# Gated sequence-mixing layer followed by a top-8 mixture-of-experts feed-forward layer

A Trainium2 kernel in raw Bass, and a series of changes to it. Each change is traced through the code, then its result is given.

Each engine runs its own instruction stream through `walk`, and semaphores alone order the engines and the DMAs. For each of the four chunks, `att` produces routed rows in `hl`, and gpsimd scatters them by `idx` into the DRAM buffer `xs[h_]` of the chunk's part. In `step`, sync loads slots into the ring `xg`, the tensor engine transposes them and runs the up and down matmuls, the scalar engine applies `Silu`, and the scalar and vector engines copy results to `ysb`, which sync stores to `ys[h_]`. In `comb`, gpsimd gathers eight rows per token from `ys[h_]` into a two-slot ring `yg`. The vector engine weighs and sums them, adds `res`, and hands `ot` to sync for the store.

## The inputs

The reference program's inputs, by name, type and shape:

~~~text
L0_attn_x: float32 [4, 512, 128]
L0_attn_norm_w: float32 [128]
L0_attn_in_w: float32 [512, 128]
L0_attn_in_b: float32 [512]
L0_attn_dwa_k: float32 [256, 1, 4]
L0_attn_dwa_b: float32 [256]
L0_attn_A: float32 [256, 16]
L0_attn_Bm: float32 [16, 256]
L0_attn_sym_k: float32 [256, 1, 9]
L0_attn_sym_b: float32 [256]
L0_attn_pw_w: float32 [256, 256]
L0_attn_pw_b: float32 [256]
L0_attn_ha_w: float32 [128, 256]
L0_attn_ha_b: float32 [128]
L0_attn_hb_w: float32 [128, 256]
L0_attn_hb_b: float32 [128]
L0_attn_fuse_w: float32 [256, 256]
L0_attn_fuse_b: float32 [256]
L0_attn_out_w: float32 [128, 256]
L0_attn_out_b: float32 [128]
L0_ffn_router_w: float32 [160, 128]
L0_ffn_expert_bias: float32 [160]
L0_ffn_w_gate: float32 [160, 64, 128]
L0_ffn_w_down: float32 [160, 128, 64]
L0_ffn_w_gate_shared: float32 [64, 128]
L0_ffn_w_down_shared: float32 [128, 64]
L0_c: float32 [4, 128]
L0_wmod: float32 [128, 768]
~~~

## The kernel

This version passes the check below. Parts that the changes do not touch are left out, as marked.

~~~python
from contextlib import ExitStack
import concourse.bass as bass
from concourse import mybir
F32 = mybir.dt.float32
F16 = mybir.dt.float16
I32 = mybir.dt.int32
U32 = mybir.dt.uint32
ALU = mybir.AluOpType
ACT = mybir.ActivationFunctionType
AX = mybir.AxisListType
P = 128
B, L, D = 4, 512, 128
DI = 2 * D
ML = DI // P
DS, DC = 16, 4
KS = 9
PADL = KS // 2
NT = L // P
E, TOPK, INTER = 160, 8, 64
ROUTED_SCALE = 2.5
PAIRS = E // 2
WS = 16.0
ES = 64.0
GROUPS = ((0,), (1, 2), (3,))
PARTS = len(GROUPS)
PART = [h for h, g in enumerate(GROUPS) for _ in g]
PLACE = [i for g in GROUPS for i, _ in enumerate(g)]
ENDS = [g[-1] for g in GROUPS]
T0 = 64
GP = 4
SLOTS = 2 * GP * T0
STATIC = PAIRS // GP
OPAGES = [len(g) * L * TOPK // T0 for g in GROUPS]
OVER = [n // (2 * GP) for n in OPAGES]
STEPS = [STATIC + n for n in OVER]
G0 = [sum(STEPS[:h]) for h in range(PARTS)]
O0 = [sum(OVER[:h]) for h in range(PARTS)]
XOV = E * T0
XROWS = [n * SLOTS for n in STEPS]
BIG = 32768.0
TBL = [sum(11 if len(g) > 1 else 7 for g in GROUPS[:h]) for h in range(PARTS + 1)]
XRING = 4
GRING = 2
FLIGHT = 3
WCOLS = 1024
PIECES = PAIRS * P // WCOLS
ZCOLS = 4096
ZEROS = [n * 2 * D // P // ZCOLS for n in XROWS]
SYMQ = 3
SPLIT = (6, 3)
NEWTON = 12
MAGIC = float(3 * 2 ** 22)
BITS = 1597463007.0
V = {}
_at = 0
for _n, _w in (("norm_w", 1), ("in_b", 4), ("dwa_b", ML), ("sym_b", ML), ("pw_b", ML),
               ("ha_b", 1), ("hb_b", 1), ("dwa_k", ML * DC), ("sym_k", ML * KS), ("A", ML * DS), ("BmT", ML * DS),
               ("cT", B), ("jcol", 1), ("phalf", 1), ("iota", E)):
    V[_n] = (_at, _w)
    _at += _w
NV = _at
M = {}
# ... lines 63 to 67 left out
NM = _at
C = {}
# ... lines 70 to 73 left out
NCST = _at
# ... lines 75 to 110 left out
    def early(n):
        nonlocal ahead
        for i in range(ahead, ahead + n):
            step(0, i)
        ahead += n
# ... lines 116 to 194 left out
def build(nc, x, vecs, mats, wmod_d, outT_d, consts, rows, frow_d, symT, rsgT, sdT, idf_c, wg_d, wd_d, out):
    xs = [nc.dram_tensor(f"xs{h}", (XROWS[h], 2 * D), F16, kind="Internal").ap() for h in range(PARTS)]
    ys = [nc.dram_tensor(f"ys{h}", (XROWS[h], D), I32, kind="Internal").ap() for h in range(PARTS)]
    with ExitStack() as ctx:
        def sb(name, shape, dt=F32):
            return ctx.enter_context(nc.sbuf_tensor(name, shape, dt))
        def sem(name):
            return ctx.enter_context(nc.semaphore(name))
        bank = [ctx.enter_context(nc.psum_tensor(f"bank{i}", [P, 512], F32)) for i in range(8)]
# ... lines 204 to 294 left out
        def v(name, i=0, n=1):
            at = V[name][0] + i
            return vec[:, at:at + n]
        def m(name, i=0, n=None):
            at, w = M[name]
            return mat[:, at + i:at + (w if n is None else i + n)]
        def k(name, rows=P):
            at, w = C[name]
            return cst[0:rows, at:at + w]
        ebias, outb = brow[0:64, 0:E], brow[0:64, E:E + D]
        s = {n: sem(n) for n in (
            "ld_vec ld_wmod ld_mat ld_outT ld_cst ld_rows ld_frow ld_sym ld_rsg ld_sd ld_idf ld_wd w_hi w_lo pool_zero x_in0 x_in1 x_in2 x_in3 "
            "zeroed0 zeroed1 zeroed2 zset pads wz_zero one_set bd_zero scb_set mod_ps mod_half mod_set wo_set "
            "ak_set fold1 fold1_sb jb_set fold2 fold2_sb fold3 fold3_sb cols_set wk_ps rout_set wa_hi wa_lo rows_ps rows_hi rows_lo "
            "wb_ps wb_set sc_ps sc_hi sc_lo nws_set winf_set win_hi win_lo sym_set wc_hi wc_lo rr_set table_set "
            "stats aggr nb_set t1_set newton h_set hn_set sq_set u_set base_set sdg_set hr_hi hr_lo hnT_ps hnT_set conv_ps s_set gate_ps gate_set "
            "y_ps gy_set o_ps x2_set stats2 aggr2 nb2_set t2_set hm_set h2_set hl_hi hl_lo h2T_ps h2T_set lg_ps pr_set sh_ps ss_set "
            "mx_set rp_set mask_set rk_ps rank_read pg past_set kx_set idx_set wk_set sm_set rs_set "
            "wt_set sd_ps t3_set one_e init_set state "
            "tbl tbl_ps tbl_ps2 tab_set sel_set "
            "tr_ps xT_set up_ps g_set gm_set dn_ps y_set y1_set st_y0 st_y1 scat0 scat1 scat2 "
            "gath0 gath1 gath2 yw comb_read z_set ot_set out_st0 out_st1"
        ).split()}
        s |= {f"ld_wg{i}": sem(f"ld_wg{i}") for i in range(PIECES // 2)}
        ld_x = [sem(f"ld_x{i}") for i in range(XRING)]
        ov = out.rearrange("b (n p) d -> (b n) p d", p=P)
        def bc(ap, n):
            return ap.rearrange("p (t o) -> p t o", o=1).broadcast_to([P, ap.shape[1], n])
        def over(ap, n):
            return ap.rearrange("p (o e) -> p o e", o=1).broadcast_to([P, n, ap.shape[1]])
        def modr(c, j, n=NT):
            return mod[:, c:c + 1, j * D:(j + 1) * D].broadcast_to([P, n, D])
        def row(c, j):
            return mod[:, c, j * D:(j + 1) * D]
        def nth(c, what):
            return {"rstd": 2 if c else 0, "rms": 1 + 2 * c, "rstd2": 9 if c == B - 1 else 4 + 2 * c}[what]
        def landed(g, ring):
            return 16 * (g // ring + 1)
        def of_flight(n, i):
            return 16 * len(range(i, n, FLIGHT))
        def nothing(*_):
            return None
        def on_act(h_, n):
            return h_ == 0 and n < STATIC
        block = ctx.enter_context(nc.Block())
        @block.sync
        def _(sp):
            sp.dma_start(vec[:], vecs).then_inc(s["ld_vec"], 16)
            xv = x.rearrange("b (n p) d -> b p n d", p=P)
            def load_chunk(c):
                sp.dma_start(res[:, c * NT:(c + 1) * NT], xv[c]).then_inc(s[f"x_in{c}"], 16)
            load_chunk(0)
            sp.dma_start(wmod, wmod_d).then_inc(s["ld_wmod"], 16)
            sp.dma_start(mat[:, 0:NM], mats).then_inc(s["ld_mat"], 16)
            sp.dma_start(symr, symT.broadcast_to([P, KS * DI])).then_inc(s["ld_sym"], 16)
            sp.dma_start(idf[:], idf_c).then_inc(s["ld_idf"], 16)
            sp.dma_start(cst[:], consts).then_inc(s["ld_cst"], 16)
            sp.dma_start(outT[:], outT_d.rearrange("p (m d) -> p m d", m=ML)).then_inc(s["ld_outT"], 16)
            sp.dma_start(brow[:], rows.broadcast_to([P, E + D])).then_inc(s["ld_rows"], 16)
            sp.dma_start(frow, frow_d).then_inc(s["ld_frow"], 16)
            load_chunk(1)
            sp.dma_start(rsg[:], rsgT).then_inc(s["ld_rsg"], 16)
            sp.dma_start(sdf[:], sdT).then_inc(s["ld_sd"], 16)
            load_chunk(2)
            load_chunk(3)
            for i in range(PIECES):
                sp.dma_start(wd[:, i * WCOLS:(i + 1) * WCOLS], wg_d[:, i * WCOLS:(i + 1) * WCOLS]).then_inc(s[f"ld_wg{i // 2}"], 16)
            def clear(h_):
                of = xs[h_].rearrange("(p r) d -> p (r d)", p=P)
                for q in range(ZEROS[h_]):
                    sp.dma_start(of[:, q * ZCOLS:(q + 1) * ZCOLS], zero).then_inc(s[f"zeroed{h_}"], 16)
            sp.wait_ge(s["zset"], 1)
            clear(0)
            for i in range(PIECES):
                sp.wait_ge(s["w_lo"], i + 1)
                sp.dma_start(wd[:, i * WCOLS:(i + 1) * WCOLS], wd_d[:, i * WCOLS:(i + 1) * WCOLS]).then_inc(s["ld_wd"], 16)
                if i == 5:
                    clear(1)
            clear(2)
            def load(h_, i):
                g = G0[h_] + i
                r = g % XRING
                if g >= XRING:
                    sp.wait_ge(s["tr_ps"], g - XRING + 1)
                sp.dma_start(xg[r], xs[h_][i * SLOTS:(i + 1) * SLOTS].rearrange("(q p) d -> p q d", p=P))\
                    .then_inc(ld_x[r], 16)
            def store(h_, i):
                g = G0[h_] + i
                sp.wait_ge(s["y_set"], g + 1)
                if i >= STATIC:
                    sp.wait_ge(s["y1_set"], O0[h_] + i - STATIC + 1)
                p_ = P if i < STATIC else T0
                sp.dma_start(ys[h_][i * SLOTS:(i + 1) * SLOTS].rearrange("(q p) d -> p q d", p=p_),
                             ysb[g % 2][0:p_, 0:SLOTS // p_].bitcast(I32)).then_inc(s[f"st_y{g % 2}"], 16)
            def step(h_, i):
                if i == 0:
                    for q in range(FLIGHT):
                        sp.wait_ge(s[f"scat{q}"], of_flight((ENDS[h_] + 1) * NT * TOPK, q))
                    if h_ == 0:
                        sp.wait_ge(s["wb_set"], 1)
                    for n in range(3):
                        load(h_, n)
                if i + 3 < STEPS[h_]:
                    load(h_, i + 3)
                if i >= 2:
                    store(h_, i - 2)
            def comb(n):
                sp.wait_ge(s["ot_set"], n + 1)
                sp.dma_start(ov[n], ot[n % 2][:]).then_inc(s[f"out_st{n % 2}"], 16)
            walk(nothing, nothing, nothing, nothing, step, comb)
            for i in range(2):
                sp.wait_ge(s[f"out_st{i}"], 16 * B * NT // 2)
        @block.gpsimd
        def _(pool):
            g = nc.gpsimd
            for i in range(2):
                g.memset(hnT[i][:, :, 0:PADL], 0.0).then_inc(s["pads"], 1)
                g.memset(hnT[i][:, :, PADL + L:], 0.0).then_inc(s["pads"], 1)
            def setup(n):
                if n == 0:
                    g.memset(ones_e[:], 1.0).then_inc(s["one_e"], 1)
                    pool.wait_ge(s["pool_zero"], 1)
                    for i in (4, 36):
                        g.memset(one64[:, i:i + 1], 1.0).then_inc(s["one_set"], 1)
                    pool.wait_ge(s["ld_vec"], 16)
                    for mm in range(ML):
                        for q in range(DC):
                            g.tensor_scalar(ak[:, mm, 32 * q:32 * q + DS], v("A", mm * DS, DS),
                                            v("dwa_k", mm * DC + q), None, ALU.mult)
                            g.tensor_copy(bm4[:, mm, 32 * q:32 * q + DS], v("BmT", mm * DS, DS))
                        for q in (0, 32):
                            g.tensor_scalar(scol[:, mm, q:q + KS], v("sym_k", mm * KS, KS), v("in_b", ML + mm), None,
                                            ALU.mult)
                            g.tensor_copy(scol[:, mm, q + KS:q + KS + 1], v("sym_b", mm))
                        last = g.tensor_copy(a1[:, mm, 32:32 + DS], v("A", mm * DS, DS))
                    last.then_inc(s["ak_set"], 1)
            def att(c, n):
                if n == "page":
                    h_ = PART[c]
                    if PLACE[c] == 0:
                        pool.wait_ge(s[f"zeroed{h_}"], 16 * ZEROS[h_])
                    pool.wait_ge(s["hl_lo"], c + 1)
                    for t in (2, 3, 0, 1):
                        if t % 2 == 0:
                            pool.wait_ge(s["idx_set"], 2 * c + 2 - t // 2)
                        for q in range(TOPK):
                            n_ = (c * NT + (2, 3, 0, 1).index(t)) * TOPK + q
                            if n_ >= FLIGHT:
                                pool.wait_ge(s[f"scat{n_ % FLIGHT}"], of_flight(n_, n_ % FLIGHT))
                            g.indirect_dma_start(xs[h_], bass.IndirectOffsetOnAxis(ap=idx[:, c * NT + t, q:q + 1], axis=0),
                                                 hl[c % 2][:, t, :], None).then_inc(s[f"scat{n_ % FLIGHT}"], 16)
            def comb(n):
                h_ = PART[n // NT]
                if n % NT == 0 and PLACE[n // NT] == 0:
                    last = G0[h_] + STEPS[h_] - 1
                    for q in (last - 1, last):
                        pool.wait_ge(s[f"st_y{q % 2}"], landed(q, 2))
                if n == 0:
                    for i in range(PARTS):
                        pool.wait_ge(s[f"zeroed{i}"], 16 * ZEROS[i])
                if n >= GRING:
                    pool.wait_ge(s["comb_read"], n - GRING + 1)
                for q in range(TOPK):
                    n_ = n * TOPK + q
                    if n_ >= FLIGHT:
                        pool.wait_ge(s[f"gath{n_ % FLIGHT}"], of_flight(n_, n_ % FLIGHT))
                    g.indirect_dma_start(yg[n % GRING][:, q, :].bitcast(I32), None, ys[h_],
                                         bass.IndirectOffsetOnAxis(ap=idx[:, n, q:q + 1], axis=0))\
                        .then_inc(s[f"gath{n_ % FLIGHT}"], 16)
            walk(setup, att, nothing, nothing, nothing, comb)
        @block.scalar
        def _(act):
            a = nc.scalar.activation
            def rows_of(b):
                act.wait_ge(s["mod_ps"], 2 * b + 1)
                a(mod[:, b, 0:512], XB[:], ACT.Copy).then_inc(s["mod_half"], 1)
                act.wait_ge(s["mod_ps"], 2 * b + 2)
                a(mod[:, b, 512:768], UB[:, 0:256], ACT.Copy).then_inc(s["mod_half"], 1)
            def taps_hi(q):
                w = slice(q * KS * DI // SYMQ, (q + 1) * KS * DI // SYMQ)
                act.wait_ge(s["sym_set"], q + 1)
                a(wc_h[:, w], symr[:, w], ACT.Copy).then_inc(s["wc_hi"], 1)
            def setup(n):
                if n == 0:
# ... lines 479 to 512 left out
            def piece(i0, i1, *_):
                for i in range(i0, i1):
                    w = slice(i * WCOLS, (i + 1) * WCOLS)
                    act.wait_ge(s[f"ld_wg{i // 2}"], 32)
                    a(wg_h[:, w], wd[:, w], ACT.Copy, scale=ES).then_inc(s["w_hi"], 1)
            def att(c, n):
# ... lines 519 to 555 left out
                        act.wait_ge(s["o_ps"], c)
                    for q in range(ML):
                        act.wait_ge(s["gate_ps"], c * ML + q + 1)
                        a(gate[:, q, :], (A3, A4)[q][:], ACT.Tanh, bias=inb2[:, q:q + 1], scale=0.5 / ES)\
                            .then_inc(s["gate_set"], 1)
                elif n == "h2":
                    act.wait_ge(s["nb2_set"], c + 1)
                    act.wait_ge(s["base_set"], min(c + 2, B))
                    for t in range(NT):
                        a(t1[:, t, :], res[:, c * NT + t, :], ACT.Identity, bias=nb2[:, t:t + 1],
                          scale=rstd2[:, t:t + 1]).then_inc(s["t2_set"], 1)
                elif n == "sign":
                    a(dum[:], v("phalf"), ACT.Sigmoid).then_inc(s["table_set"], 1)
                elif n == "turn2":
                    if c >= 2:
                        for i in range(FLIGHT):
                            act.wait_ge(s[f"scat{i}"], of_flight((c - 1) * NT * TOPK, i))
                    act.wait_ge(s["h2_set"], c * 2 + 2)
                    a(hl[c % 2][:, :, 0:D], h[:], ACT.Copy).then_inc(s["hl_hi"], 1)
                    act.wait_ge(s["h2T_ps"], c + 1)
                    a(h2T[:], TB[:], ACT.Copy).then_inc(s["h2T_set"], 1)
                elif n == "logit":
                    if c >= 2:
                        act.wait_ge(s["wk_set"], (c - 1) * NT * TOPK)
                    for q in range(2):
                        act.wait_ge(s["lg_ps"], 2 * c + q + 1)
                        a(pr[c % 2][:, 2 * q:2 * q + 2, :],
                          (A4, A3)[q][:, 0:2 * E].rearrange("p (n e) -> p n e", n=2),
                          ACT.Sigmoid).then_inc(s["pr_set"], 1)
                    act.wait_ge(s["sh_ps"], c + 1)
                    if c:
                        act.wait_ge(s["sd_ps"], c)
                    a(ss32[:], TB[0:INTER, :], ACT.Silu).then_inc(s["ss_set"], 1)
            def step(h_, i):
                if i < STEPS[h_]:
                    g = G0[h_] + i
                    act.wait_ge(s["tr_ps"], g + 1)
                    if g >= 2:
                        act.wait_ge(s["up_ps"], g - 1)
                    a(xT[g % 2].rearrange("p a s -> p (a s)"), XBh, ACT.Copy).then_inc(s["xT_set"], 1)
                if 1 <= i <= STEPS[h_]:
                    g = G0[h_] + i - 1
                    b = g % 2
                    act.wait_ge(s["up_ps"], g + 1)
                    if g >= 2:
                        act.wait_ge(s["dn_ps"], g - 1)
                    if g == 0:
                        act.wait_ge(s["bd_zero"], 1)
                    if i - 1 < STATIC:
                        u = UB[:].rearrange("p (q s) -> p q s", q=GP)
                        for half in range(2):
                            p_ = slice(64 * half, 64 * half + 64)
                            last = a(bd[b][p_, :, p_], u[p_, :, p_], ACT.Silu, scale=1.0 / ES)
                        last.then_inc(s["g_set"], 1)
                    else:
                        a(go[b], UB[:], ACT.Silu, scale=1.0 / ES).then_inc(s["g_set"], 1)
                if i >= 2 and on_act(h_, i - 2):
                    g = G0[h_] + i - 2
                    act.wait_ge(s["dn_ps"], g + 1)
                    if g >= 2:
                        act.wait_ge(s[f"st_y{g % 2}"], landed(g - 2, 2))
                    a(ysb[g % 2][:, 0:GP].rearrange("p q d -> p (q d)"), YB[:], ACT.Copy).then_inc(s["y_set"], 1)
                if i - 2 >= STATIC:
                    g = G0[h_] + i - 2
                    act.wait_ge(s["dn_ps"], g + 1)
                    act.wait_ge(s[f"st_y{g % 2}"], landed(g - 2, 2))
                    a(ysb[g % 2][0:T0, GP:2 * GP].rearrange("p q d -> p (q d)"), A1[0:T0], ACT.Copy).then_inc(s["y1_set"], 1)
            walk(setup, att, piece, nothing, step, nothing)
        @block.vector
        def _(dve):
            e = nc.vector
            def newton(dst, src, eps, n):
                at, w = NEWTON * n, src.shape[1]
                v_, q_, i_ = nv[:, 0:w], nq[:, 0:w], ni[:, 0:w]
                e.tensor_scalar(v_, src, eps, None, ALU.add).then_inc(s["newton"], 1)
                dve.wait_ge(s["newton"], at + 1)
                e.tensor_scalar(i_, v_.bitcast(I32), 1, None, ALU.logical_shift_right).then_inc(s["newton"], 1)
                dve.wait_ge(s["newton"], at + 2)
                e.tensor_scalar(dst.bitcast(I32), i_, -1.0, BITS, ALU.mult, ALU.add).then_inc(s["newton"], 1)
# ... lines 635 to 644 left out
            def mod_of(b):
                dve.wait_ge(s["mod_half"], 2 * b + 2)
                gv = mod[:, b].rearrange("p (q j d) -> p q j d", q=2, j=3)
                e.tensor_scalar(gv[:, :, 1, :], gv[:, :, 1, :], 1.0, None, ALU.add).then_inc(s["mod_set"], 1)
                e.tensor_scalar(gsgn, gv[:, :, 2, :], 0.0, 2.0, ALU.is_ge, ALU.mult).then_inc(s["mod_set"], 1)
                dve.wait_ge(s["mod_set"], 5 * b + 2)
                e.scalar_tensor_tensor(out=gmag, in0=gsgn, scalar=-1.0, in1=gv[:, :, 2, :], op0=ALU.add, op1=ALU.mult)\
                    .then_inc(s["mod_set"], 1)
                dve.wait_ge(s["mod_set"], 5 * b + 3)
                e.tensor_scalar(gmag, gmag, 0.25, None, ALU.max).then_inc(s["mod_set"], 1)
                dve.wait_ge(s["mod_set"], 5 * b + 4)
                e.scalar_tensor_tensor(out=gv[:, :, 2, :], in0=gsgn, scalar=-1.0, in1=gmag, op0=ALU.add, op1=ALU.mult)\
                    .then_inc(s["mod_set"], 1)
            def taps(q):
                return slice(q * KS * DI // SYMQ, (q + 1) * KS * DI // SYMQ)
            def sym(q):
                w = symr[:, taps(q)].rearrange("p (t o) -> p t o", o=DI)
                e.tensor_tensor(w, w, over(winf[:, DI:], KS // SYMQ), ALU.mult).then_inc(s["sym_set"], 1)
            def taps_lo(q):
                dve.wait_ge(s["wc_hi"], q + 1)
                e.tensor_tensor(wc_l[:, taps(q)], symr[:, taps(q)], wc_h[:, taps(q)], ALU.subtract).then_inc(s["wc_lo"], 1)
            e.memset(pool_d[:, 640:1793], 0.0).then_inc(s["pool_zero"], 1)
            e.memset(pool_c[:], 0.0).then_inc(s["zset"], 1)
            def setup(n):
                if n == 1:
                    dve.wait_ge(s["ld_vec"], 16)
                    mod_of(0)
                    e.tensor_scalar(nws[:], v("norm_w"), WS, None, ALU.mult).then_inc(s["nws_set"], 1)
                    e.tensor_scalar(inb2[:], v("in_b", 0, ML), 0.5, None, ALU.mult).then_inc(s["nws_set"], 1)
                elif n == 2:
                    dve.wait_ge(s["ld_mat"], 16)
# ... lines 676 to 742 left out
            def piece(h0, h1, i0, i1):
                for i in range(i0, i1):
                    w = slice(i * WCOLS, (i + 1) * WCOLS)
                    dve.wait_ge(s["w_hi"], i + 1)
                    e.scalar_tensor_tensor(out=wg_l[:, w], in0=wd[:, w], scalar=ES, in1=wg_h[:, w], op0=ALU.mult,
                                           op1=ALU.subtract).then_inc(s["w_lo"], 1)
            def att(c, n):
# ... lines 750 to 836 left out
                elif n == "logit":
                    dve.wait_ge(s["hl_hi"], c + 1)
                    e.tensor_tensor(hl[c % 2][:, :, D:], h[:], hl[c % 2][:, :, 0:D], ALU.subtract).then_inc(s["hl_lo"], 1)
                elif n == "wk":
                    b = c % 2
# ... lines 842 to 845 left out
                            done = (c * NT + t) * TOPK + q
                            if t * TOPK + q >= 3:
                                dve.wait_ge(s["wk_set"], done - 2)
                            e.scalar_tensor_tensor(out=junk[(t * TOPK + q) % 3], in0=key[b][:, t, :],
                                                   scalar=kx[b][:, t, q:q + 1], in1=pr[b][:, t, :], op0=ALU.is_equal,
                                                   op1=ALU.mult, accum_out=wk[:, t, q:q + 1]).then_inc(s["wk_set"], 1)
                    dve.wait_ge(s["sm_set"], c + 1)
                    e.tensor_scalar(sme[:], sm[b][:], 1e-9, 1.0 / ROUTED_SCALE, ALU.add, ALU.mult).then_inc(s["rs_set"], 1)
                    dve.wait_ge(s["rs_set"], 2 * c + 1)
                    e.reciprocal(rs[:], sme[:]).then_inc(s["rs_set"], 1)
                    dve.wait_ge(s["rs_set"], 2 * c + 2)
                    dve.wait_ge(s["wk_set"], (c + 1) * NT * TOPK)
                    e.tensor_tensor(wt[:, tiles, :], wk[:], bc(rs[:], TOPK), ALU.mult).then_inc(s["wt_set"], 1)
                elif n == "mask":
                    b = c % 2
                    if c == 0:
                        dve.wait_ge(s["mod_ps"], 2 * B)
                    for t in range(NT):
                        dve.wait_ge(s["pr_set"], 2 * c + t // 2 + 1)
                        e.max(mx[:, t, :], pr[b][:, t, :]).then_inc(s["mx_set"], 1)
                    for t in range(NT):
                        dve.wait_ge(s["mx_set"], c * NT + t + 1)
                        last = e.match_replace(key[b][:, t, :], mx[:, t, :], pr[b][:, t, :], 2.0)
                    last.then_inc(s["rp_set"], 1)
                    dve.wait_ge(s["rp_set"], c + 1)
                    e.tensor_tensor(mask[:], key[b][:], pr[b][:], ALU.is_gt).then_inc(s["mask_set"], 1)
                elif n == "page":
                    b, i = c % 2, PLACE[c]
                    at = sum((6, 8)[j] for j in PLACE[:c])
                    count = A3[:, 2 * E:3 * E]
                    def then(last):
                        nonlocal at
                        at += 1
                        last.then_inc(s["pg"], 1)
                        dve.wait_ge(s["pg"], at)
# ... lines 881 to 900 left out
                    for n_, q in enumerate((1, 0)):
                        kq = key[b][:, 2 * q:2 * q + 2, :]
                        r = (A4, A3)[q][:, 0:2 * E].rearrange("p (n e) -> p n e", n=2)
                        po = 2 * (2 * c + n_)
                        dve.wait_ge(s["rk_ps"], 2 * c + n_ + 1)
                        dve.wait_ge(s["past_set"], po)
                        e.tensor_tensor(kq, r, over(hc[i][:], 2), ALU.add).then_inc(s["past_set"], 1)
                        e.scalar_tensor_tensor(out=past, in0=r, scalar=0.0, in1=over(jump[:], 2), op0=ALU.is_ge,
                                               op1=ALU.mult).then_inc(s["rank_read"], 1)
                        dve.wait_ge(s["rank_read"], 2 * c + n_ + 1)
                        dve.wait_ge(s["past_set"], po + 1)
                        e.tensor_tensor(kq, kq, past, ALU.add).then_inc(s["past_set"], 1)
# ... lines 913 to 915 left out
                        last.then_inc(s["kx_set"], 1)
                        dve.wait_ge(s["kx_set"], 2 * c + n_ + 1)
                        e.tensor_scalar(idx[:, c * NT + 2 * q:c * NT + 2 * q + 2, :], kx[b][:, 2 * q:2 * q + 2, :], 0.0, None,
                                        ALU.add).then_inc(s["idx_set"], 1)
                elif n == "weigh":
# ... lines 921 to 923 left out
                    if PLACE[c] == 0 and c not in ENDS:
                        e.tensor_copy(seen1[:], held[:]).then_inc(s["state"], 1)
                        e.tensor_scalar(pages1[:], fresh[:], 1.0, None, ALU.add).then_inc(s["state"], 1)
                        e.scalar_tensor_tensor(out=jump[:], in0=fresh[:], scalar=0.0, in1=jump[:], op0=ALU.is_gt,
                                               op1=ALU.mult).then_inc(s["state"], 1)
# ... lines 929 to 946 left out
                def then(last):
                    nonlocal at
                    at += 1
                    last.then_inc(s["tbl"], 1)
                    dve.wait_ge(s["tbl"], at)
                def col(i):
                    return tcol[:, i:i + 1]
# ... lines 954 to 970 left out
            def step(h_, i):
                if STATIC < i <= STEPS[h_]:
                    g = G0[h_] + i - 1
                    b = g % 2
                    if i - 1 == STATIC:
                        dve.wait_ge(s["sel_set"], h_ + 1)
                    dve.wait_ge(s["g_set"], g + 1)
                    j0 = (i - 1 - STATIC) * 2 * GP
                    g3 = go[b].rearrange("p (j t) -> p j t", t=T0)
                    e.tensor_tensor(g3, g3, bc(sel[h_][:, j0:j0 + 2 * GP], T0), ALU.mult).then_inc(s["gm_set"], 1)
                if i >= 2 and not on_act(h_, i - 2):
                    g = G0[h_] + i - 2
                    dve.wait_ge(s["dn_ps"], g + 1)
                    if g >= 2:
                        dve.wait_ge(s[f"st_y{g % 2}"], landed(g - 2, 2))
                    p_ = P if i - 2 < STATIC else T0
                    e.tensor_copy(ysb[g % 2][0:p_, 0:GP].rearrange("p q d -> p (q d)"), YB[0:p_]).then_inc(s["y_set"], 1)
            def comb(n):
                y = yg[n % GRING]
                at = 3 * n
                for i in range(FLIGHT):
                    dve.wait_ge(s[f"gath{i}"], of_flight((n + 1) * TOPK, i))
                dve.wait_ge(s["wt_set"], n // NT + 1)
                e.tensor_tensor(y, y, bc(wt[:, n, :], D), ALU.mult).then_inc(s["yw"], 1)
                dve.wait_ge(s["yw"], at + 1)
                e.tensor_tensor(y[:, 0:4], y[:, 0:4], y[:, 4:8], ALU.add).then_inc(s["yw"], 1)
                dve.wait_ge(s["yw"], at + 2)
                e.tensor_tensor(y[:, 0:2], y[:, 0:2], y[:, 2:4], ALU.add).then_inc(s["yw"], 1)
                dve.wait_ge(s["yw"], at + 3)
                e.tensor_tensor(zo[:], y[:, 0], y[:, 1], ALU.add).then_inc(s["comb_read"], 1)
                dve.wait_ge(s["comb_read"], n + 1)
                e.tensor_tensor(zo[:], zo[:], row(n // NT, 5), ALU.mult).then_inc(s["z_set"], 1)
                dve.wait_ge(s["z_set"], n + 1)
                if n >= 2:
                    dve.wait_ge(s[f"out_st{n % 2}"], 16 * (n // 2))
                dve.wait_ge(s["t3_set"], n // NT + 1)
                e.tensor_tensor(ot[n % 2][:], zo[:], res[:, n, :], ALU.add).then_inc(s["ot_set"], 1)
            walk(setup, att, piece, table, step, comb)
        @block.tensor
        def _(pe):
            mm = nc.tensor.matmul
            turn = nc.tensor.transpose
            def split(dst, lhs, rhs, start=True, stop=True):
                (lh, ll), (rh, rl) = lhs, rhs
                mm(dst, lh, rh, start=start, stop=False)
                mm(dst, ll, rh, start=False, stop=False)
                return mm(dst, lh, rl, start=False, stop=stop)
            def rows_of(b):
                if b:
                    pe.wait_ge(s["mod_half"], 2 * b)
                mm(XB[:], scb[:, b, :], wmod[:, 0:512]).then_inc(s["mod_ps"], 1)
                mm(UB[:, 0:256], scb[:, b, :], wmod[:, 512:768]).then_inc(s["mod_ps"], 1)
            def setup(n):
                if n == 0:
# ... lines 1025 to 1078 left out
            def taps(q, hn, k0, i0, i1, w_h, w_l, bk, start, ready):
                for i in range(i0, i1):
                    if ready and i % (KS // SYMQ) == 0:
                        pe.wait_ge(s["wc_lo"], i // (KS // SYMQ) + 1)
                    w = slice(i * DI + q * P, i * DI + (q + 1) * P)
                    split(bk[:], (w_h[:, w], w_l[:, w]),
                          (hn[:, 0, i + k0:i + k0 + L], hn[:, 1, i + k0:i + k0 + L]),
                          start=start and i == i0, stop=False)
            def att(c, n):
                hn = hnT[c % 2]
                if n == "turn":
# ... lines 1090 to 1093 left out
                    elif c >= 2:
                        pe.wait_ge(s["t3_set"], c - 1)
                        if c - 2 in ENDS:
                            pe.wait_ge(s["sel_set"], ENDS.index(c - 2) + 1)
                    for a, t_ in enumerate((hr_h, hr_l)):
                        for t in range(NT):
# ... lines 1100 to 1199 left out
            def table(h_, stage):
                if stage:
                    n_ = OPAGES[h_]
                    pe.wait_ge(s["tbl"], TBL[h_ + 1])
                    pe.wait_ge(s["tbl_ps"], h_ + 1)
                    pe.wait_ge(s["t3_set"], ENDS[h_] + 1)
                    mm(TB[0:1, 0:n_], tcol[:, 4:5], idf[:, 0:n_])
                    mm(TB[:, n_:2 * n_], par_b[:], idf[:, 0:n_]).then_inc(s["tbl_ps2"], 1)
            at = {}
            def step(h_, i):
                if i < STEPS[h_]:
# ... lines 1211 to 1214 left out
                    else:
                        pe.wait_ge(s["xT_set"], g)
                    pe.wait_ge(ld_x[r], landed(g, XRING))
                    for a in range(2):
                        for q in range(GP):
                            last = turn(XBh[:, a * 512 + q * P:a * 512 + (q + 1) * P], xg[r][:, q, a * D:(a + 1) * D],
                                        k("id"))
                    last.then_inc(s["tr_ps"], 1)
                if 1 <= i <= STEPS[h_]:
                    n = i - 1
                    g = G0[h_] + n
                    x_ = xT[g % 2]
                    pe.wait_ge(s["xT_set"], g + 1)
                    if g:
                        pe.wait_ge(s["g_set"], g)
                    else:
                        pe.wait_ge(s["mod_half"], 2 * B)
# ... lines 1232 to 1236 left out
                    else:
# ... lines 1238 to 1244 left out
                        for j in range(2 * GP):
                            w, c_ = bass.ds(at[g][j], P), slice(j * T0, (j + 1) * T0)
                            last = split(UB[:, c_], (wg_h[:, w], wg_l[:, w]), (x_[:, 0, c_], x_[:, 1, c_]))
                    last.then_inc(s["up_ps"], 1)
                if i >= 2:
                    n = i - 2
                    g = G0[h_] + n
                    b = g % 2
                    if g:
                        pe.wait_ge(s["y_set"], g)
                    else:
                        pe.wait_ge(s["rows_lo"], 1)
                        pe.wait_ge(s["ld_wd"], 16 * PIECES)
                    if n < STATIC:
                        pe.wait_ge(s["g_set"], g + 1)
                        for q in range(GP):
                            w = slice((n * GP + q) * P, (n * GP + q + 1) * P)
                            last = mm(YB[:, q * D:(q + 1) * D], bd[b][:, q, :], wd[:, w])
                    else:
                        o = O0[h_] + n - STATIC
                        pe.wait_ge(s["gm_set"], o + 1)
                        if o:
                            pe.wait_ge(s["y1_set"], o)
                        else:
                            pe.wait_ge(s["gy_set"], 2 * B)
                        for j in range(2 * GP):
                            last = mm((YB, A1)[j // GP][0:T0, j % GP * D:(j % GP + 1) * D], go[b][:, j * T0:(j + 1) * T0],
                                      wd[:, bass.ds(at[g][j], P)])
                    last.then_inc(s["dn_ps"], 1)
            walk(setup, att, nothing, table, step, nothing)
_W = "L0_attn_"
_F = "L0_ffn_"
def kernel(**inputs):
# ... lines 1278 to 1281 left out
    def blocks(t):
        return np.concatenate(np.split(t.reshape(t.shape[0], -1), t.shape[0] // P), 1)
# ... lines 1284 to 1286 left out
    vecs = np.concatenate([blocks(t) for t in (
        w["norm_w"], w["in_b"], w["dwa_b"], w["sym_b"], w["pw_b"], w["ha_b"], w["hb_b"],
        w["dwa_k"], w["sym_k"], w["A"], w["Bm"].T, a["L0_c"].T)]
        + [p + E, (p >= 64).astype(np.float32), np.tile(np.arange(E, dtype=np.float32), (P, 1))], 1)
# ... lines 1291 to 1317 left out
    args = [nc.dram_tensor(n, t.shape, mybir.dt.from_np(t.dtype), kind="ExternalInput").ap()
            for n, t in arrays.items()]
    out = nc.dram_tensor("out_dram", (B, L, D), F32, kind="ExternalOutput").ap()
# ... lines 1321 to 1324 left out
~~~

## The check

Each version is built for the chip and then run in the instruction-level simulator with its race detector on. The run must end, and the outputs must be finite and agree with the reference within bounds. A version can fail by a data race (a PSUM bank conflict among them), a semaphore race, a deadlock, NaN or inf, wrong values, a read of memory that it has not written, or a refusal by the build. The simulator fills memory that was never written with NaN and refuses most reads of bytes that still belong to an earlier tile.

## Change 1, to the kernel above

~~~diff
--- before.py
+++ after.py
@@ -455,12 +455,9 @@
                 if n >= GRING:
                     pool.wait_ge(s["comb_read"], n - GRING + 1)
                 for q in range(TOPK):
-                    n_ = n * TOPK + q
-                    if n_ >= FLIGHT:
-                        pool.wait_ge(s[f"gath{n_ % FLIGHT}"], of_flight(n_, n_ % FLIGHT))
                     g.indirect_dma_start(yg[n % GRING][:, q, :].bitcast(I32), None, ys[h_],
                                          bass.IndirectOffsetOnAxis(ap=idx[:, n, q:q + 1], axis=0))\
-                        .then_inc(s[f"gath{n_ % FLIGHT}"], 16)
+                        .then_inc(s[f"gath{n % GRING}"], 16)
             walk(setup, att, nothing, nothing, nothing, comb)
         @block.scalar
         def _(act):
~~~

The change removes the wait in gpsimd's `comb` that limits gathers in flight and makes each gather increment `gath{n % GRING}` instead of `gath{n_ % FLIGHT}`. Two things are to be checked: whether every count that the vector engine's `comb` waits for on `gath0`, `gath1` and `gath2` is reached, and whether those counts together mean that all eight gathers into `yg[n % GRING]` have landed.

`then_inc(s[f"gath{n % GRING}"], 16)` with `GRING = 2` touches only `gath0` and `gath1`; a tile's eight gathers add 128 to one of them. For `n` = 0 the vector engine's loop over `range(FLIGHT)` awaits `of_flight(8, i)`: 48 on `gath0`, 48 on `gath1`, 32 on `gath2`. Tile 1's gathers, which need no `comb_read`, supply `gath1`. Nothing increments `gath2`, so its 32 is never reached.

That loop waits on `gath0` before `gath2`. With the wait inside the `q` loop gone, gpsimd issues all eight gathers of tile 0 back to back on `gath0`. The Trainium skill's page "DMA: Bandwidth & Descriptors" states that DMAs in flight on one semaphore fill each other's counts. Any three of the eight, or parts of all of them, therefore meet the 48.

The count neither names the gathers that landed nor covers all eight, while the multiply by `wt` reads all of `yg[0]`. This ambiguous wait on `gath0` is a semaphore race, met before the hang on `gath2`.

Verdict: it fails with a semaphore race.

Result: the version failed with a semaphore race.

~~~text
SemaphoreRace: DVE (I-3879) waits for semaphore $235 gath0 >= 48, which can be met by Pool (I-1129) (incremented it to 16), Pool (I-1132) (incremented it to 32), Pool (I-1135) (incremented it to 48) and also by Pool (I-1144) (incremented it to 96), Pool (I-1147) (incremented it to 112), Pool (I-1150) (incremented it to 128): on hardware the wait may pass after either.
~~~

## Change 2, to the kernel above

~~~diff
--- before.py
+++ after.py
@@ -312,8 +312,8 @@
             "mx_set rp_set mask_set rk_ps rank_read pg past_set kx_set idx_set wk_set sm_set rs_set "
             "wt_set sd_ps t3_set one_e init_set state "
             "tbl tbl_ps tbl_ps2 tab_set sel_set "
-            "tr_ps xT_set up_ps g_set gm_set dn_ps y_set y1_set st_y0 st_y1 scat0 scat1 scat2 "
-            "gath0 gath1 gath2 yw comb_read z_set ot_set out_st0 out_st1"
+            "tr_ps xT_set up_ps g_set gm_set dn_ps y_set y1_set st_y0 st_y1 scat0 scat1 scat2 scat3 "
+            "gath0 gath1 yw comb_read z_set ot_set out_st0 out_st1"
         ).split()}
         s |= {f"ld_wg{i}": sem(f"ld_wg{i}") for i in range(PIECES // 2)}
         ld_x = [sem(f"ld_x{i}") for i in range(XRING)]
@@ -330,8 +330,6 @@
             return {"rstd": 2 if c else 0, "rms": 1 + 2 * c, "rstd2": 9 if c == B - 1 else 4 + 2 * c}[what]
         def landed(g, ring):
             return 16 * (g // ring + 1)
-        def of_flight(n, i):
-            return 16 * len(range(i, n, FLIGHT))
         def nothing(*_):
             return None
         def on_act(h_, n):
@@ -388,8 +386,8 @@
                              ysb[g % 2][0:p_, 0:SLOTS // p_].bitcast(I32)).then_inc(s[f"st_y{g % 2}"], 16)
             def step(h_, i):
                 if i == 0:
-                    for q in range(FLIGHT):
-                        sp.wait_ge(s[f"scat{q}"], of_flight((ENDS[h_] + 1) * NT * TOPK, q))
+                    for c in GROUPS[h_]:
+                        sp.wait_ge(s[f"scat{c}"], 16 * NT * TOPK)
                     if h_ == 0:
                         sp.wait_ge(s["wb_set"], 1)
                     for n in range(3):
@@ -438,11 +436,8 @@
                         if t % 2 == 0:
                             pool.wait_ge(s["idx_set"], 2 * c + 2 - t // 2)
                         for q in range(TOPK):
-                            n_ = (c * NT + (2, 3, 0, 1).index(t)) * TOPK + q
-                            if n_ >= FLIGHT:
-                                pool.wait_ge(s[f"scat{n_ % FLIGHT}"], of_flight(n_, n_ % FLIGHT))
                             g.indirect_dma_start(xs[h_], bass.IndirectOffsetOnAxis(ap=idx[:, c * NT + t, q:q + 1], axis=0),
-                                                 hl[c % 2][:, t, :], None).then_inc(s[f"scat{n_ % FLIGHT}"], 16)
+                                                 hl[c % 2][:, t, :], None).then_inc(s[f"scat{c}"], 16)
             def comb(n):
                 h_ = PART[n // NT]
                 if n % NT == 0 and PLACE[n // NT] == 0:
@@ -455,12 +450,9 @@
                 if n >= GRING:
                     pool.wait_ge(s["comb_read"], n - GRING + 1)
                 for q in range(TOPK):
-                    n_ = n * TOPK + q
-                    if n_ >= FLIGHT:
-                        pool.wait_ge(s[f"gath{n_ % FLIGHT}"], of_flight(n_, n_ % FLIGHT))
                     g.indirect_dma_start(yg[n % GRING][:, q, :].bitcast(I32), None, ys[h_],
                                          bass.IndirectOffsetOnAxis(ap=idx[:, n, q:q + 1], axis=0))\
-                        .then_inc(s[f"gath{n_ % FLIGHT}"], 16)
+                        .then_inc(s[f"gath{n % GRING}"], 16)
             walk(setup, att, nothing, nothing, nothing, comb)
         @block.scalar
         def _(act):
@@ -568,8 +560,7 @@
                     a(dum[:], v("phalf"), ACT.Sigmoid).then_inc(s["table_set"], 1)
                 elif n == "turn2":
                     if c >= 2:
-                        for i in range(FLIGHT):
-                            act.wait_ge(s[f"scat{i}"], of_flight((c - 1) * NT * TOPK, i))
+                        act.wait_ge(s[f"scat{c - 2}"], 16 * NT * TOPK)
                     act.wait_ge(s["h2_set"], c * 2 + 2)
                     a(hl[c % 2][:, :, 0:D], h[:], ACT.Copy).then_inc(s["hl_hi"], 1)
                     act.wait_ge(s["h2T_ps"], c + 1)
@@ -988,8 +979,7 @@
             def comb(n):
                 y = yg[n % GRING]
                 at = 3 * n
-                for i in range(FLIGHT):
-                    dve.wait_ge(s[f"gath{i}"], of_flight((n + 1) * TOPK, i))
+                dve.wait_ge(s[f"gath{n % GRING}"], 16 * TOPK * (n // GRING + 1))
                 dve.wait_ge(s["wt_set"], n // NT + 1)
                 e.tensor_tensor(y, y, bc(wt[:, n, :], D), ALU.mult).then_inc(s["yw"], 1)
                 dve.wait_ge(s["yw"], at + 1)
~~~

The change gives the scatters one semaphore per chunk and the gathers one per `yg` slot, removes the `FLIGHT` waits, and rewrites the consumers' waits to match. Two things are to be checked: whether the count awaited on `gath{n % GRING}` can be reached only by tile `n`'s gathers and earlier ones, and whether each reader of `xs` and rewriter of `hl` waits for all scatters concerned.

A tile's eight gathers add 8 × 16 = 128 to `gath{n % GRING}`, and the vector engine awaits `16 * TOPK * (n // GRING + 1)`. Tile `n + 2` shares the semaphore, but gpsimd first waits for `comb_read` to reach `n + 1`. That increment sits on the add of `y[:, 0]` and `y[:, 1]`, behind the vector engine's wait for tile `n`'s full count. So the semaphore stands at exactly `128 * (n // GRING)` when tile `n`'s gathers start, and only all eight of them raise it to the awaited value. The same `comb_read` wait keeps `yg[n % GRING]` from being overwritten early.

Each chunk sends 4 × 8 = 32 scatters on its own `scat{c}`, and every waiter asks for `16 * NT * TOPK` = 512, the final total, which no subset reaches. In sync's `step`, `GROUPS[h_]` lists exactly the chunks whose `PART` selects `xs[h_]`. In `turn2` the scalar engine waits on `scat{c - 2}` before it rewrites `hl[c % 2]`, and the vector engine's half follows through `hl_hi`.

Verdict: it passes the check.

Result: the version passed the check.

## Change 3, on top of change 2

~~~diff
--- before.py
+++ after.py
@@ -41,7 +41,7 @@
 TBL = [sum(11 if len(g) > 1 else 7 for g in GROUPS[:h]) for h in range(PARTS + 1)]
 XRING = 4
 GRING = 2
-FLIGHT = 3
+FLIGHT = 2
 WCOLS = 1024
 PIECES = PAIRS * P // WCOLS
 ZCOLS = 4096
@@ -436,6 +436,9 @@
                         if t % 2 == 0:
                             pool.wait_ge(s["idx_set"], 2 * c + 2 - t // 2)
                         for q in range(TOPK):
+                            issued = (2, 3, 0, 1).index(t) * TOPK + q
+                            if issued > FLIGHT:
+                                pool.wait_ge(s[f"scat{c}"], 16 * (issued - FLIGHT))
                             g.indirect_dma_start(xs[h_], bass.IndirectOffsetOnAxis(ap=idx[:, c * NT + t, q:q + 1], axis=0),
                                                  hl[c % 2][:, t, :], None).then_inc(s[f"scat{c}"], 16)
             def comb(n):
@@ -450,6 +453,9 @@
                 if n >= GRING:
                     pool.wait_ge(s["comb_read"], n - GRING + 1)
                 for q in range(TOPK):
+                    issued = n // GRING * TOPK + q
+                    if q > FLIGHT:
+                        pool.wait_ge(s[f"gath{n % GRING}"], 16 * (issued - FLIGHT))
                     g.indirect_dma_start(yg[n % GRING][:, q, :].bitcast(I32), None, ys[h_],
                                          bass.IndirectOffsetOnAxis(ap=idx[:, n, q:q + 1], axis=0))\
                         .then_inc(s[f"gath{n % GRING}"], 16)
~~~

The change sets `FLIGHT` to 2 and makes gpsimd wait on `scat{c}` or `gath{n % GRING}` for `16 * (issued - FLIGHT)` before issuing later scatters and gathers. Two things are to be checked: whether every awaited count is supplied by DMAs already issued, and whether each such count is reached in a determined way while other DMAs that increment the same semaphore are in flight.

The scatters' `issued`, `(2, 3, 0, 1).index(t) * TOPK + q`, is the number already sent on `scat{c}`, 0 to 31 in a chunk. The largest wait is 16 × 29 = 464, below the 16 × 31 = 496 that those scatters add. For gathers, `n // GRING * TOPK + q` counts the same way. Every count is supplied, so no wait hangs.

In chunk 0 the test `issued > FLIGHT` is first true at `issued` = 3. Three scatters have then gone out on `scat0` with no wait between them, and gpsimd waits for 16. The Trainium skill's page "DMA: Bandwidth & Descriptors" says that DMAs in flight on one semaphore fill each other's counts. Any of the three, or parts of several, meets the 16: a semaphore race. Gathers repeat the fault at `q` = 3, but `ys` is filled only after `scat0` reaches 512.

Readers of `xs` and rewriters of `hl` wait for the full 512, so this limit guards no bytes: an early pass breaks the check's rule but makes no reader take wrong bytes.

Verdict: it fails with a semaphore race.

Result: the version failed with a semaphore race.

~~~text
SemaphoreRace: Pool (I-607) waits for semaphore $232 scat0 >= 16, which can be met by Pool (I-598) (incremented it to 16) and also by Pool (I-604) (incremented it to 48): on hardware the wait may pass after either.
~~~

## Change 4, on top of change 2

~~~diff
--- before.py
+++ after.py
@@ -436,6 +436,9 @@
                         if t % 2 == 0:
                             pool.wait_ge(s["idx_set"], 2 * c + 2 - t // 2)
                         for q in range(TOPK):
+                            issued = (2, 3, 0, 1).index(t) * TOPK + q
+                            if issued > FLIGHT:
+                                pool.wait_ge(s[f"scat{c}"], 16 * (issued - FLIGHT))
                             g.indirect_dma_start(xs[h_], bass.IndirectOffsetOnAxis(ap=idx[:, c * NT + t, q:q + 1], axis=0),
                                                  hl[c % 2][:, t, :], None).then_inc(s[f"scat{c}"], 16)
             def comb(n):
@@ -450,6 +453,9 @@
                 if n >= GRING:
                     pool.wait_ge(s["comb_read"], n - GRING + 1)
                 for q in range(TOPK):
+                    issued = n // GRING * TOPK + q
+                    if q > FLIGHT:
+                        pool.wait_ge(s[f"gath{n % GRING}"], 16 * (issued - FLIGHT))
                     g.indirect_dma_start(yg[n % GRING][:, q, :].bitcast(I32), None, ys[h_],
                                          bass.IndirectOffsetOnAxis(ap=idx[:, n, q:q + 1], axis=0))\
                         .then_inc(s[f"gath{n % GRING}"], 16)
~~~

The change makes gpsimd wait for `16 * (issued - FLIGHT)` on `scat{c}` or `gath{n % GRING}` before it issues later scatters and gathers, with `FLIGHT` at 3. Two things are to be checked: whether each awaited count is reached in a determined way while several DMAs increment the same semaphore, and whether `issued` matches the DMAs already issued on that semaphore, in the order `(2, 3, 0, 1)` for scatters.

With `FLIGHT` at 3, the test `issued > FLIGHT` lets the scatters with `issued` 0, 1, 2 and 3 of chunk 0 go out without a wait on `scat0`. Before the next one, gpsimd waits for `16 * (4 - 3)` = 16. All four are in flight on that one semaphore, and each delivers its 16 as single increments from SDMA engines that finish independently. Any of the four scatters, or parts of several, brings `scat0` to 16. The wait was meant for the first scatter but does not identify it, which is a semaphore race.

The index itself is right. Following the order `(2, 3, 0, 1)`, `issued` equals the number of scatters already sent on `scat{c}`, and `n // GRING * TOPK + q` equals the gathers already sent on `gath{n % GRING}`. No wait asks for more than has been issued. The gathers have the same fault at `q` = 4, met later because they read `ys`, filled after `scat0` reaches 512.

Consumers await full totals, so an early pass breaks the check's rule but makes no consumer take wrong bytes.

Verdict: it fails with a semaphore race.

Result: the version failed with a semaphore race.

~~~text
SemaphoreRace: Pool (I-610) waits for semaphore $232 scat0 >= 16, which can be met by Pool (I-598) (incremented it to 16) and also by Pool (I-607) (incremented it to 64): on hardware the wait may pass after either.
~~~
